# A change to a kernel

A Trainium2 kernel in raw Bass. Each change is traced through the code before it is run; then its result is given, and at the end why.

## The kernel

This version passes the check below. Parts that the changes do not touch are left out, as marked.

~~~python
import concourse.bass as bass
from concourse import mybir
from contextlib import ExitStack
F32 = mybir.dt.float32
F32R = mybir.dt.float32r
BF16 = mybir.dt.bfloat16
I32 = mybir.dt.int32
ALU = mybir.AluOpType
ACT = mybir.ActivationFunctionType
AX = mybir.AxisListType
P = 128
B, N, D = 4, 1024, 256
NIMG = 512
DP = 4
TB = N // P
T = B * TB
KC = D // P
HEADS, DH = 16, 64
INNER = HEADS * DH
PAIRS = HEADS // 2
LH = 8
LINNER = LH * DH
# ... lines 23 to 28 left out
SPLITS = T // 2 - 1
FW = -(-(KC * W1C + (HC + 1) * D) // SPLITS) * SPLITS
LN_EPS = 1e-5
MASKED = -1.0e37
LOWEST = -3.0e38
RSQRT_SEED = float(0x5F3759DF)
ROPE_BASE = 10000.0
WINDOW = 128
class Memory:
    def __init__(self, nc):
        self.nc = nc
        base = (nc.sbuf_base + 63) // 64 * 64
# ... lines 41 to 47 stand in the diff
    def place(self, at, end, *wanted):
        out = []
        for name, shape, dt in wanted:
            size = 2 if dt == BF16 else 4
            for n in shape[1:]:
                size *= n
            out.append(self.nc.alloc_sbuf_tensor_at(name, shape, dt, offset=at))
            at += (size + 31) // 32 * 32
            assert at <= end, (name, at, end)
        return out, at
def f32(ap):
    return ap.bitcast(F32)
class Count:
    def __init__(self, sem, credit):
        self.sem, self.credit = sem, credit
    def after(self, n):
        return self.sem, self.credit + n
# ... lines 65 to 68 left out
        self.eng, self.sem, self.base, self.n = eng, sem, 0, 0
# ... lines 70 to 79 left out
def rsqrt(nc, chain, out, tmp, val, steps=3):
    chain(nc.vector.tensor_scalar(out.bitcast(I32), val.bitcast(I32), -0.5, RSQRT_SEED, ALU.mult, ALU.add))
    for _ in range(steps):
        chain(nc.vector.tensor_tensor(tmp, out, out, ALU.mult))
        chain(nc.vector.scalar_tensor_tensor(tmp, tmp, -0.5, val, ALU.mult, ALU.mult))
        chain(nc.vector.scalar_tensor_tensor(out, tmp, 1.5, out, ALU.add, ALU.mult))
class Stats:
    def __init__(self, st, n, groups, mean, rstd, tmp, dev):
        self.st, self.n, self.groups, self.mean, self.rstd, self.tmp, self.dev = st, n, groups, mean, rstd, tmp, dev
    def finish(self, nc, chain):
        self.variance(nc, chain)
        self.deviation(nc, chain)
    def variance(self, nc, chain):
        n, g = self.n, self.groups
        v = self.st.rearrange("p n (g k) -> p n g k", k=3)
        mean, rstd, tmp, dev = self.mean, self.rstd, self.tmp, self.dev
        chain(nc.vector.tensor_reduce(rstd, v[:, :, :, 1], AX.X, ALU.add))
        chain(nc.vector.tensor_scalar(mean, rstd, 1.0 / g, None, ALU.mult))
        chain(nc.vector.tensor_tensor(dev, v[:, :, :, 1], mean.unsqueeze(2).to_broadcast([P, n, g]), ALU.subtract))
        chain(nc.vector.tensor_tensor(dev, dev, dev, ALU.mult))
        chain(nc.vector.tensor_reduce(tmp, dev, AX.X, ALU.add))
        chain(nc.vector.tensor_reduce(rstd, v[:, :, :, 2], AX.X, ALU.add))
        chain(nc.vector.tensor_scalar(rstd, rstd, 1.0 / D, LN_EPS, ALU.mult, ALU.add))
        chain(nc.vector.scalar_tensor_tensor(dev[:, :, 0], tmp, 1.0 / g, rstd, ALU.mult, ALU.add))
    def deviation(self, nc, chain):
        rsqrt(nc, chain, self.rstd, self.tmp, self.dev[:, :, 0])
STATS_STEPS = 8 + 10
def tok_phase(nc, s, mem, K, A):
# ... lines 108 to 110 left out
    (xin, xth, xtl), _ = mem.place(mem.x, mem.const,
# ... lines 112 to 114 left out
    (wh, wl, ws, wrow), _ = mem.place(mem.tail, mem.end,
                                      ("tok_w_hi", [P, NC, D], F32R), ("tok_w_lo", [P, NC, D], F32R),
                                      ("tok_ws", [P, KC, D], F32), ("tok_wrow", [P, D * DP], F32))
    (wraw, bgrest, bgpart), _ = mem.place(mem.wb, mem.wa, ("tok_w_raw", [P, NC, D], F32),
                                          ("tok_bias_rest", [3, INNER], F32), ("tok_bias_part", [3, INNER], BF16))
    assert B == 4 and JT >= KC, "one of the four weight matrices of the attention is split a batch"
    x_t = A.x.rearrange("b (j p) i d -> b j p (i d)", p=P)
    with nc.Block() as block:
        @block.sync
        def _(sp):
            sp.dma_start(K.ident[:], A.ident).then_inc(s.ident.sem, 16)
            sp.dma_start(ws[:], A.tok_ws.rearrange("(c p) i -> p c i", p=P)).then_inc(s.tok_ws.sem, 16)
            sp.dma_start(wrow[:], A.tok_w.rearrange("(a o) d -> a (o d)", a=1).to_broadcast([P, D * DP])
                         ).then_inc(s.tok_wrow.sem, 16)
            with sp.Fori(0, B) as b:
                for j in range(JT):
                    sp.wait_ge(*s.tok_xt.room(2 * (JT * b + j) + 1, 2 * JT))
                    sp.dma_start(xin[:, j:j + 1, :], x_t[bass.ds(b, 1), j].rearrange("b p c -> p b c")
                                 ).then_inc(s.tok_in[j].sem, 16)
                sp.dma_start(K.H[:, bass.ds(TB * b + JT, TB - JT), :], A.txt.rearrange("b (j p) c -> p (b j) c", p=P)
                             [:, bass.ds((TB - JT) * b, TB - JT), :]).then_inc(s.txt_in.sem, 16)
            sp.wait_ge(*s.txt_in.after(16 * B))
        @block.scalar
        def _(act):
# ... lines 139 to 145 left out
            def take(b, j):
                act.wait_ge(*s.tok_mm.after(JT * b + j + 1))
                nc.scalar.activation(K.H[:, bass.ds(TB * b + j, 1), :], ps[:, 4 + j % 2:5 + j % 2, 0:D],
                                     ACT.Copy).then_inc(s.tok_h.sem, 1)
            with act.Fori(0, B) as b:
                for j in range(JT):
# ... lines 152 to 158 left out
                    if j >= JT - KC:
                        c = j - (JT - KC)
                        act.wait_ge(*s.attn_w.after(16 * len(K.attn_raw)))
                        nc.scalar.activation(K.attn_wh[:, bass.ds(b, 1), c], K.attn_wraw[:, bass.ds(b, 1), c],
# ... lines 163 to 165 left out
        def _(dve):
            chain = Chain(dve, s.bias.sem)
            rest, part, rows = bgrest, bgpart, K.attn_bgrows
            dve.wait_ge(*s.bias_in.after(16))
            dve.wait_ge(*s.ident.after(16))
            def bias_row(k):
                chain(nc.vector.tensor_copy(part[:], rest[:]))
                if k == 0:
                    chain(nc.vector.tensor_scalar(rows[:], part[:], K.ident[0:3, 0:1], None, ALU.mult))
                else:
                    chain(nc.vector.scalar_tensor_tensor(rows[:], part[:], K.ident[0:3, k:k + 1], rows[:],
                                                         ALU.mult, ALU.add))
                if k < 2:
                    chain(nc.vector.tensor_tensor(rest[:], rest[:], part[:], ALU.subtract))
# ... lines 180 to 184 left out
            for d in range(DP):
                for c in range(KC):
                    last = nc.vector.tensor_tensor(wraw[:, d * KC + c, :], ps[:, 6, c * D:(c + 1) * D],
                                                   wr[:, :, d], ALU.mult)
                last.then_inc(s.tok_wraw.sem, 1)
            bias_row(2)
            for d in range(DP):
                dve.wait_ge(*s.tok_whi.after(d + 1))
                w = slice(d * KC, (d + 1) * KC)
                nc.vector.tensor_tensor(wl[:, w], wraw[:, w], f32(wh[:, w]), ALU.subtract).then_inc(s.tok_wlo.sem, 1)
            with dve.Fori(0, B) as b:
                for j in range(JT):
                    for half in range(2):
                        dve.wait_ge(*s.tok_hi.after(2 * (JT * b + j) + half + 1))
                        nc.vector.tensor_tensor(
# ... lines 200 to 202 left out
                            ALU.subtract).then_inc(s.tok_lo.sem, 1)
# ... lines 204 to 210 left out
        def _(pe):
            pe.wait_ge(*s.ident.after(16))
# ... lines 213 to 242 left out
def attention_phase(nc, s, mem, K, A):
    ps = K.ps
    H = K.H
# ... lines 246 to 252 left out
    (xth, xtl, th, og), _ = mem.place(
        mem.x, mem.const, ("attn_xT_hi", [P, KC, N], F32R), ("attn_xT_lo", [P, KC, N], F32R),
        ("attn_tanh", [P, 2, INNER], F32), ("attn_out", [P, 2, INNER], F32))
    (ks, vs, kv, oth, otl), _ = mem.place(
        mem.wb, mem.wa, ("attn_k", [P, 2, INNER], F32), ("attn_v", [P, 2, PAIRS, VC], F32),
        ("attn_kv", [P, PAIRS, OC], F32), ("attn_oT_hi", [P, PAIRS, P], F32R),
        ("attn_oT_lo", [P, PAIRS, P], F32R))
    (qt, ex, xn, o1, ones, mean, rs, tmp, dev, st, z, zd), _ = mem.place(
        mem.tail, mem.end, ("attn_qT", [P, PAIRS, 2 * P], F32), ("attn_exp", [P, 2, 512], F32),
        ("attn_xn", [P, 2, D], F32), ("attn_o1", [P, 2, 384], F32),
        ("attn_ones", [3, P], BF16), ("attn_mean", [P, TB], F32), ("attn_rstd", [P, TB], F32),
        ("attn_tmp", [P, TB], F32), ("attn_dev", [P, TB, 2], F32), ("attn_stats", [P, TB, 6], F32),
        ("attn_z", [P, 6], F32), ("attn_den", [P, 6], F32))
    bgrows = K.attn_bgrows
    AB, OB, TF, TH = 32, 24, 32, 24
    def t_fill(b, u, k):
        return 8 + TF * b + 8 * (u - 1) + k
    def t_hi(b, u, k):
        return 8 + TH * b + 6 * (u - 1) + k
    with nc.Block() as block:
        @block.sync
        def _(sp):
            for dst, src in K.ffn_consts:
                sp.dma_start(dst, src, allow_slow_non_contiguous=True).then_inc(s.consts_in.sem, 16)
            sp.wait_ge(*s.zeroed.after(1))
            sp.dma_start(A.scratch[0:1, :], K.zrow[:]).then_inc(s.consts_in.sem, 16)
            sp.wait_ge(*s.consts_in.after(16 * (len(K.ffn_consts) + 1)))
        @block.gpsimd
        def _(pool):
            nc.gpsimd.memset(K.zrow[:], 0.0).then_inc(s.zeroed.sem, 1)
# ... lines 283 to 286 left out
            nc.gpsimd.tensor_tensor(wol[:], woraw[:], f32(woh[:]), ALU.subtract).then_inc(s.attn_wo_lo.sem, 1)
        @block.scalar
        def _(act):
# ... lines 290 to 307 left out
            def ot_hi(b, u, which):
                act.wait_ge(*s.attn_t_full.after(t_fill(b, u, 2) if which else t_fill(b, u, -3)))
                for half in range(2):
                    k = 3 * which + half
                    act.wait_ge(*s.attn_t_full.after(t_fill(b, u, k) + 1))
                    nc.scalar.activation(oth[:, 4 * half:4 * half + 4, :].rearrange("p c t -> p (c t)"),
                                         ps[:, 6 + k % 2], ACT.Copy).then_inc(s.attn_t_hi.sem, 1)
            with act.Fori(0, B) as b:
# ... lines 316 to 324 left out
                for u in range(TB // 2):
# ... lines 326 to 335 left out
                    if u:
                        for w in range(2):
                            xt_hi(6 + w, 2 * u - 2 + w, t_hi(b, u, 4 + w), t_fill(b, u, 6 + w))
# ... lines 339 to 341 left out
                for w in range(2):
                    xt_hi(6 + w, 2 * u - 2 + w, t_hi(b, u, 4 + w), t_fill(b, u, 6 + w))
        @block.vector
        def _(dve):
            chain = Chain(dve, s.attn_dve.sem)
            def stats(tile, j):
                return nc.vector.bn_stats(st[:, j, :], H[:, tile, :])
            norm = Stats(st[:], TB, 2, mean[:], rs[:], tmp[:], dev[:])
            def normalise(tile, j):
                nc.vector.tensor_scalar(xn[:, j % 2], H[:, tile, :], mean[:, j:j + 1], rs[:, j:j + 1],
                                        ALU.subtract, ALU.mult).then_inc(s.attn_xn.sem, 1)
            def xt_lo(t_bank, tile, hi_n):
                dve.wait_ge(*s.attn_t_hi.after(hi_n + 1))
                cols = slice(tile * P, (tile + 1) * P)
                nc.vector.tensor_tensor(xtl[:, :, cols], ps[:, t_bank, 0:D].rearrange("p (c t) -> p c t", c=KC),
                                        f32(xth[:, :, cols]), ALU.subtract).then_inc(s.attn_t_done.sem, 1)
# ... lines 358 to 360 left out
            norm.finish(nc, chain)
# ... lines 362 to 375 left out
            def ot_lo(b, u, which):
                for half in range(2):
                    dve.wait_ge(*s.attn_t_hi.after(t_hi(b, u, 2 * which + half) + 1))
                    m = slice(4 * half, 4 * half + 4)
                    nc.vector.tensor_tensor(otl[:, m, :].rearrange("p c t -> p (c t)"), ps[:, 6 + (3 * which + half) % 2],
                                            f32(oth[:, m, :].rearrange("p c t -> p (c t)")),
                                            ALU.subtract).then_inc(s.attn_t_done.sem, 1)
            def residual(b, u, which):
                dve.wait_ge(*s.attn_t_full.after(t_fill(b, u, 3 * which + 2) + 1))
                tile = H[:, bass.ds(TB * b + 2 * u - 2 + which, 1), :]
                nc.vector.tensor_tensor(tile, ps[:, 6 + which % 2:7 + which % 2, 0:D], tile, ALU.add).then_inc(s.attn_t_done.sem, 1)
            def gated(b, n, *groups):
                for g in groups:
# ... lines 389 to 392 left out
                    chain(nc.vector.tensor_scalar(zd[:, 0:2 * w].rearrange("p (m e) -> p m e", e=2), out[:, :, P:OC],
                                                  1e-6, 2.0 * DH ** 0.5, ALU.max, ALU.mult))
                    chain(nc.vector.reciprocal(z[:, 0:2 * w], zd[:, 0:2 * w]))
                    zb = z[:, 0:2 * w].rearrange("p (m e) -> p m e", e=2).unsqueeze(3).to_broadcast([P, w, 2, DH])
                    chain(nc.vector.tensor_tensor(o1[:, g % 2, 0:w * P].rearrange("p (m e d) -> p m e d", e=2, d=DH),
                                                  out[:, :, 0:P].rearrange("p m (e d) -> p m e d", e=2), zb, ALU.mult))
                    if g == 0:
                        dve.wait_ge(*s.attn_b_done.after(AB * b + 16 + 2 * n + 2))
                    nc.vector.scalar_tensor_tensor(og[:, n % 2, m0 * P:m1 * P], th[:, n % 2, m0 * P:m1 * P], 1.0,
                                                   o1[:, g % 2, 0:w * P], ALU.add, ALU.mult).then_inc(s.attn_o.sem, 1)
# ... lines 403 to 405 left out
            with dve.Fori(0, B) as b:
                chain.rebase(start + PER_BATCH * b)
                dve.wait_ge(*s.attn_t_done.after(t_fill(b, 1, 0)))
                nxt = TB * ((b + 1) % B)
                for j in range(TB):
                    for half in range(2):
                        feature(AB * b + 2 * j + half, half, ks[:, j % 2, half * HALF:(half + 1) * HALF])
                    last = stats(bass.ds(nxt + j, 1), j)
                chain(last)
                norm.finish(nc, chain)
                dve.wait_ge(*s.attn_kv_mm.after(TB * b + TB))
                for g, (m0, m1) in enumerate(GROUPS):
                    acc = ps[:, 4 + g, 0:(m1 - m0) * VC].rearrange("p (m c) -> p m c", c=VC)
                    for e in range(2):
                        r = slice(e * DH, (e + 1) * DH)
                        nc.vector.tensor_copy(kv[r, m0:m1, e * DH:(e + 1) * DH], acc[r, :, e * DH:(e + 1) * DH])
                        last = nc.vector.tensor_copy(kv[r, m0:m1, P + e:P + e + 1], acc[r, :, P:VC])
                last.then_inc(s.attn_kv.sem, 1)
                for u in range(TB // 2 + 1):
                    if u:
                        for w in range(2):
                            normalise(bass.ds(nxt + 2 * u - 2 + w, 1), 2 * u - 2 + w)
# ... lines 428 to 439 left out
                        gated(b, 2 * u, 0, 1, 2)
                        gated(b, 2 * u + 1, 0)
                    if u:
                        residual(b, u, 1)
                    if u < TB // 2:
                        gated(b, 2 * u + 1, 1)
                    if u:
                        for w in range(2):
# ... lines 448 to 453 stand in the diff
            def xt(bank, xn_n, slot, fill_n):
                pe.wait_ge(*s.attn_xn.after(xn_n + 1))
                pe.wait_ge(*s.attn_t_done.room(fill_n, 2))
                for c in range(KC):
                    last = nc.tensor.transpose(ps[:, bank, c * P:(c + 1) * P], xn[:, slot, c * P:(c + 1) * P], K.ident[:])
                last.then_inc(s.attn_t_full.sem, 1)
            for j in range(TB):
                xt(6 + j % 2, j, j % 2, j)
# ... lines 462 to 473 left out
            def kv_products(b, j):
                pe.wait_ge(*s.attn_feat.after(AB * b + 2 * j + 2))
                pe.wait_ge(*s.attn_b_done.after(AB * b + 2 * j + 2))
                for g, (m0, m1) in enumerate(GROUPS):
# ... lines 478 to 506 left out
            def out_transposes(b, u, which):
                n = 2 * (u - 1) + which
                pe.wait_ge(*s.attn_o.after(OB * b + 3 * n + 3))
                for half in range(2):
                    k = 3 * which + half
                    pe.wait_ge(*s.attn_t_done.room(t_fill(b, u, k), 2))
                    for i in range(4):
                        m = 4 * half + i
                        last = nc.tensor.transpose(ps[:, 6 + k % 2, i * P:(i + 1) * P],
                                                   og[:, which, m * P:(m + 1) * P], K.ident[:])
                    last.then_inc(s.attn_t_full.sem, 1)
            def out_products(b, u, which):
                k = 3 * which + 2
                pe.wait_ge(*s.attn_t_done.after(t_fill(b, u, k)))
# ... lines 521 to 525 left out
            with pe.Fori(0, B) as b:
                pe.wait_ge(*s.attn_t_done.after(t_fill(b, 1, 0)))
# ... lines 528 to 536 left out
                for u in range(TB // 2 + 1):
# ... lines 538 to 562 left out
                    if u:
                        for w in range(2):
                            xt(6 + w, TB * (b + 1) + 2 * u - 2 + w, w, t_fill(b, u, 6 + w))
                    if u < TB // 2:
                        outputs(b, u, 1, 2)
def wait(eng, count, n):
    if not isinstance(n, int) or n > 0:
        eng.wait_ge(*count.after(n))
def local_phase(nc, s, mem, K, A, layer):
    ps, X = K.ps, K.X
    wh, wl, woh, wol = K.qkv_h, K.qkv_l, K.wo_h, K.wo_l
    LW = KC * 3 * LINNER + LPAIRS * D
# ... lines 575 to 581 stand in the diff
        (f"l{layer}_rot", [P, 2, LINNER], F32), (f"l{layer}_qT", [P, LPAIRS, P], F32),
        (f"l{layer}_kT", [P, 2, LPAIRS, P], F32), (f"l{layer}_v", [P, 2, LINNER], F32),
        (f"l{layer}_probs", [P, LPAIRS, 4 * P], F32), (f"l{layer}_probsT", [P, 2, 4 * P], F32),
        (f"l{layer}_o", [P, LINNER], F32), (f"l{layer}_oT_hi", [P, LINNER], F32R),
        (f"l{layer}_oT_lo", [P, LINNER], F32R), (f"l{layer}_cos", [P, TB, 2, DH], F32),
        (f"l{layer}_sin", [P, TB, 2, DH], F32), (f"l{layer}_mask_even", [P, 2 * P], F32),
        (f"l{layer}_mask_odd", [P, 2 * P], F32), (f"l{layer}_mask_prev", [P, P], F32),
        (f"l{layer}_flags", [P, T // 2], F32), (f"l{layer}_negs", [P, T // 2], F32),
        (f"l{layer}_qkscale", [P, 2, DH], F32), (f"l{layer}_ss", [P, 2 * LH], F32),
# ... lines 591 to 597 stand in the diff
            rebase and rebase(None)
            step(n, n, True, n >= 1, False)
        with eng.Fori(1, T // 2) as p:
            rebase and rebase(p - 1)
            piece and piece(p - 1)
            for r in range(2):
                step(2 * p + r, r, True, True, True)
        rebase and rebase(T // 2 - 1)
        step(T, 0, False, True, True)
        step(T + 1, 1, False, False, True)
    def turn(r, k):
        return 5 + (r + k) % 2
    OT, Y, XT = 0, 1, 4
    PT = (2, 3, 5, 6)
# ... lines 612 to 623 stand in the diff
            sp.wait_ge(*s.padded.after(1))
            for dst, src in K.mlp_loads(layer):
                sp.dma_start(dst, src).then_inc(K.mlp_in.sem, 16)
            with sp.Fori(0, T // 2) as p:
                for r in range(2):
                    sp.wait_ge(*s.y_done.after(2 * p + r + 1))
                    sp.dma_start(A.scratch[bass.ds((2 * p + r) * P + 1, P), :].rearrange("(o p) c -> p o c", o=1),
                                 X[:, bass.ds(2 * p + r, 1), P:D]).then_inc(s.stored[r].sem, 16)
            for r in range(2):
                sp.wait_ge(*s.stored[r].after(16 * (T // 2)))
            sp.wait_ge(*K.mlp_in.after(16 * len(K.mlp_loads(layer)) * (layer + 1)))
        @block.gpsimd
        def _(pool):
# ... lines 637 to 640 left out
            nc.gpsimd.memset(xt[:, 1].bitcast(F32), 0.0).then_inc(s.set.sem, 1)
            def window(t):
# ... lines 643 to 647 left out
                r = rot[:].rearrange("p a (h d) -> p (a h) d", d=DH)
                nc.gpsimd.tensor_tensor(r, r, rn[:].unsqueeze(2).to_broadcast([P, 2 * LH, DH]),
                                        ALU.mult).then_inc(s.rotated.sem, 1)
            with pool.Fori(0, 2) as t:
                window(t)
            with pool.Fori(1, T // 2) as p:
                window(2 * p)
                pool.wait_ge(*s.ffn_hi.after(p))
                piece = bass.ds((FW // SPLITS) * (p - 1), FW // SPLITS)
                nc.gpsimd.tensor_tensor(K.w_l[:, piece], K.w_raw[:, piece], f32(K.w_h[:, piece]), ALU.subtract)
                window(2 * p + 1)
        @block.scalar
        def _(act):
            if layer == 0:
                act.wait_ge(*K.local_in.after(16 * len(K.local_loads(layer))))
                for piece in PIECES:
                    nc.scalar.activation(K.local_h[:, piece], K.local_raw[:, piece], ACT.Copy).then_inc(s.w_hi.sem, 1)
# ... lines 665 to 669 left out
            def exps(t, pair):
                wait(act, s.negmax, 2 * t + pair // 2 + 1)
                for e in range(2):
                    h = 2 * pair + e
                    v = pm[:, pair, e * 2 * P:(e + 1) * 2 * P]
                    last = nc.scalar.activation(v, v, ACT.Exp, bias=nb[:, h:h + 1], scale=8.0,
                                                accum_out=rsum[:, h:h + 1])
# ... lines 677 to 680 left out
            def step(n, r, a, b, c):
# ... lines 682 to 688 left out
                if b:
                    for k, dst in enumerate((qt[:], kt[:, 1 - r])):
# ... lines 691 to 707 left out
                    nc.scalar.activation(vv[:, r], ps[:, 2], ACT.Copy).then_inc(s.v_done.sem, 1)
            def ffn_piece(k):
                act.wait_ge(*K.mlp_in.after(16 * len(K.mlp_loads(layer)) * (layer + 1)))
                piece = bass.ds((FW // SPLITS) * k, FW // SPLITS)
                nc.scalar.activation(K.w_h[:, piece], K.w_raw[:, piece], ACT.Copy).then_inc(s.ffn_hi.sem, 1)
            x_hi(0, 0, turn(1, XT))
            schedule(act, step, piece=ffn_piece)
        @block.vector
# ... lines 716 to 738 stand in the diff
                chain(nc.vector.tensor_tensor(lo, ps[:, bank, 0:D].rearrange("p (c w) -> p c w", c=KC), f32(hi),
                                              ALU.subtract))
                flag = 1.0 if r else flags[:, bass.ds(t // 2 if isinstance(t, int) else x_lo.pair, 1)]
                nc.vector.tensor_scalar(xt[:, r, :, XW - 1:XW], f32(xt[:, 1 - r, :, 2 * XW - 3:2 * XW - 2]), flag, None,
                                        ALU.mult).then_inc(s.x_done.sem, 1)
            def scores(t, half, mask):
                wait(dve, s.scored, 2 * t + half + 1)
                nc.vector.memset(idle[:], 0.0)
                for h in range(4 * half, 4 * half + 4):
                    pair, e, at = h // 2, h % 2, h // 2 % 2 * 2 * P
                    last = nc.vector.tensor_tensor_reduce(
                        pm[:, pair, e * 2 * P:(e + 1) * 2 * P], ps[:, 3 + e, at:at + 2 * P],
                        mask[:], 1.0, LOWEST, ALU.add, ALU.max, mx[:, h:h + 1])
# ... lines 752 to 754 left out
                nc.vector.tensor_scalar(nb[:, h], mx[:, h], -8.0, None, ALU.mult).then_inc(s.negmax.sem, 1)
            def normalise(dst, t):
                tile = bass.ds(t, 1)
                return nc.vector.tensor_scalar(dst, K.H[:, tile], mean[:, tile], rs[:, tile], ALU.subtract, ALU.mult)
            def x_copy(t, r):
                tile = bass.ds(t, 1)
                if layer == 0:
                    last = normalise(xc[:, r:r + 1], t)
                else:
                    last = nc.vector.tensor_scalar(xc[:, r:r + 1], X[:, tile], 1.0, None, ALU.mult)
                last.then_inc(s.x_copied.sem, 1)
            def step(n, r, a, b, c):
                if a:
                    x_copy((n + 1) % T, 1 - r)
                    if layer == 0:
                        normalise(X[:, bass.ds(n, 1)], n)
                mask = mask_o if r == 0 else mask_e
                if b and r == 1:
                    p = (n - 1) // 2 if isinstance(n, int) else step.pair
                    chain(nc.vector.tensor_scalar(mask_e[:, P:2 * P], prev[:], negs[:, bass.ds(p, 1)], None, ALU.add))
                if a:
                    wait(dve, s.squared, n + 1)
                    wait(dve, s.summed, n)
                    w = bass.ds(n % TB, 1)
                    q = ps[:, 0:2].rearrange("p a (h d) -> p a h d", d=DH)
                    cw = cos[:, w].rearrange("p o a d -> p a o d").to_broadcast([P, 2, LH, DH])
                    nc.vector.tensor_tensor(t1[:].rearrange("p a (h d) -> p a h d", d=DH), q, cw, ALU.mult)
                    t2v = t2[:].rearrange("p a (h d) -> p a h d", d=DH)
                    for e in range(2):
                        here, there = slice(e * HF, (e + 1) * HF), slice((1 - e) * HF, (2 - e) * HF)
                        sw = sin[:, w, :, here].rearrange("p o a d -> p a o d").to_broadcast([P, 2, LH, HF])
                        last = nc.vector.tensor_tensor(t2v[:, :, :, here], q[:, :, :, there], sw, ALU.mult)
                    last.then_inc(s.turned.sem, 1)
                if c:
                    wait(dve, s.o_hi, n - 1)
                    nc.vector.tensor_tensor(otl[:], ps[:, turn(r, OT)], f32(oth[:]), ALU.subtract).then_inc(s.o_done.sem, 1)
                if b:
                    scores(n - 1, 0, mask)
                if c:
                    wait(dve, s.y_full, n - 1)
                    tile = X[:, bass.ds(n - 2, 1), :]
                    nc.vector.tensor_tensor(tile, ps[:, turn(r, Y):turn(r, Y) + 1, 0:D], tile, ALU.add).then_inc(s.y_done.sem, 1)
                if a:
                    chain(nc.vector.tensor_reduce(ss[:], sq[:].rearrange("p a (h d) -> p (a h) d", d=DH), AX.X, ALU.add))
                if b:
                    scores(n - 1, 1, mask)
                if a:
                    x_lo(n + 1, 1 - r, turn(r, XT))
                    wait(dve, s.rotated, n)
                    chain(nc.vector.tensor_scalar(ss[:], ss[:], 1e-24, None, ALU.max))
                    rsqrt(nc, chain, rn[:], tmp[:], ss[:])
                    dve.sem_inc(s.rnorm.sem, 1)
                if b:
                    wait(dve, s.o_full, n)
                    chain(nc.vector.reciprocal(rinv[:], rsum[:]))
                    nc.vector.tensor_tensor(osb[:].rearrange("p (h d) -> p h d", d=DH),
# ... lines 811 to 817 stand in the diff
                    chain.rebase(chain.base + chain.n)
                elif isinstance(p, int):
                    assert 2 * chain.n == 2 * PER_PAIR, (chain.n, PER_PAIR)
                    chain.rebase(marks[0] + PER_PAIR * p)
                else:
                    marks.append(chain.base + chain.n)
                    chain.rebase(marks[0] + PER_PAIR * p)
                    step.pair = p + 1
                    x_lo.pair = p + 2 - (p + 2) // (T // 2) * (T // 2) if isinstance(p, int) else (p + 2) % (T // 2)
# ... lines 827 to 829 left out
        def _(pe):
            def x_t(t, r, bank):
                wait(pe, s.x_copied, t + 1)
                for c in range(KC):
                    last = nc.tensor.transpose(ps[:, bank, c * P:(c + 1) * P],
                                               xc[:, r, c * P:(c + 1) * P], K.ident[:])
# ... lines 836 to 843 left out
            def score(t, half):
                for pair in (2 * half, 2 * half + 1):
                    for e in range(2):
                        rows, at = slice(e * DH, (e + 1) * DH), pair % 2 * 2 * P
# ... lines 848 to 850 left out
            def probs_t(t, pair, r):
                wait(pe, s.exped, 4 * t + pair + 1)
                for k in range(4):
                    last = nc.tensor.transpose(ps[:, turn(r, PT[pair]), k * P:(k + 1) * P],
                                               pm[:, pair, k * P:(k + 1) * P], K.ident[:])
                last.then_inc(s.p_t.sem, 1)
            def values(t, pair):
                wait(pe, s.p_done, 4 * t + pair + 1)
                for e in range(2):
                    h = 2 * pair + e
                    for w in range(2):
                        last = nc.tensor.matmul(ps[:, 7, h * DH:(h + 1) * DH],
                                                pt[:, pair % 2, (2 * e + w) * P:(2 * e + w + 1) * P],
                                                vv[:, w, h * DH:(h + 1) * DH], start=(w == 0), stop=(w == 1))
                if pair == LPAIRS - 1:
                    last.then_inc(s.o_full.sem, 1)
            def step(n, r, a, b, c):
# ... lines 868 to 873 left out
                if c:
                    wait(pe, s.o_norm, n - 1)
                    for m in range(LPAIRS):
                        last = nc.tensor.transpose(ps[:, turn(r, OT), m * P:(m + 1) * P], osb[:, m * P:(m + 1) * P],
                                                   K.ident[:])
                    last.then_inc(s.o_t.sem, 1)
                if b:
                    wait(pe, s.rotated, n)
                    wait(pe, s.masked, 2 * t)
                    for k in range(2):
                        for m in range(LPAIRS):
                            last = nc.tensor.transpose(ps[:, 3 + k, m * P:(m + 1) * P], rot[:, k, m * P:(m + 1) * P],
                                                       K.ident[:])
# ... lines 887 to 921 left out
            if layer == 0:
                pe.wait_ge(*s.w_lo.after(len(PIECES)))
            schedule(pe, step)
def mlp_phase(nc, s, mem, K, A, layer, last_layer):
# ... lines 926 to 929 left out
    NG = T // G
    C = HC + 1
    n = f"m{layer}_"
    (sh, hn, hf, nh, nl, gl, uf, uh, ul, xb, st, mean, rs, tmp, dev), _ = mem.place(
        K.mlp_end, mem.end, (n + "shifted", [P, 2, G, P], F32), (n + "hn", [P, G, D], F32),
# ... lines 935 to 937 left out
        (n + "mean", [P, G], F32), (n + "rstd", [P, G], F32), (n + "tmp", [P, G], F32), (n + "dev", [P, G, 4], F32))
# ... lines 939 to 945 left out
    with nc.Block() as block:
        @block.sync
        def _(sp):
            sp.dma_start(sh[:, 0], A.scratch[0:GT, :].rearrange("(j p) c -> p j c", p=P)).then_inc(s.sh_in[0].sem, 16)
            if not last_layer:
                for dst, src in K.local_loads(layer + 1):
                    sp.dma_start(dst, src).then_inc(K.local_in.sem, 16)
            with sp.Fori(0, NG // 2) as p:
                for r in range(2):
                    g = 2 * p + r
                    sp.wait_ge(*s.normed.room(g + 1, 2))
                    sp.dma_start(sh[:, 1 - r], A.scratch[bass.ds((g + 1) % NG * GT, GT), :]
                                 .rearrange("(j p) c -> p j c", p=P)).then_inc(s.sh_in[1 - r].sem, 16)
            if last_layer:
                out = A.out.rearrange("b (j p) c -> p (b j) c", p=P)
                with sp.Fori(0, NG // 2) as p:
                    for r in range(2):
                        sp.wait_ge(*s.y_done.after(G * (2 * p + r) + G))
                        sp.dma_start(out[:, bass.ds(G * (2 * p + r), G), :], X[:, bass.ds(G * (2 * p + r), G), :]
                                     ).then_inc(s.stored[r].sem, 16)
                for r in range(2):
                    sp.wait_ge(*s.stored[r].after(16 * (NG // 2)))
            for r in range(2):
                sp.wait_ge(*s.sh_in[r].after(16 * (NG // 2 + 1 - r)))
            if not last_layer:
                sp.wait_ge(*K.local_in.after(16 * len(K.local_loads(layer)) * (layer + 2)))
        @block.gpsimd
        def _(pool):
            with pool.Fori(0, NG) as g:
                if not last_layer:
                    pool.wait_ge(*s.local_hi.after(g + 1))
                    piece = bass.ds(K.local_piece * g, K.local_piece)
# ... lines 978 to 983 left out
                if last_layer:
                    pool.wait_ge(*s.based.after(2 * g + 1))
                    nc.gpsimd.tensor_tensor(xb[:], xb[:], K.H[:, tiles], ALU.add).then_inc(s.based.sem, 1)
        @block.scalar
        def _(act):
# ... lines 989 to 996 left out
            def group(g, r):
                for c in range(C):
# ... lines 999 to 1001 left out
                    if c < HC:
                        nc.scalar.activation(gl[:, c % 2], ps[:, bank + 1], ACT.Gelu,
                                             bias=K.b1[:, layer, HC + c:HC + c + 1]).then_inc(s.gelu.sem, 1)
                    else:
                        nc.scalar.activation(gl[0:HR, c % 2], ps[GR:GR + HR, bank], ACT.Gelu,
                                             bias=K.b1[GR:GR + HR, layer, 2 * HC:2 * HC + 1]).then_inc(s.gelu.sem, 1)
                    hidden_hi(c, C * g + c)
                    if c == 2 and not last_layer:
                        act.wait_ge(*K.local_in.after(16 * len(K.local_loads(layer)) * (layer + 2)))
                        piece = bass.ds(K.local_piece * g, K.local_piece)
# ... lines 1012 to 1018 left out
        def _(dve):
# ... lines 1020 to 1033 left out
            def normalise(g, r, tiles=range(G)):
                first = G * (g % NG)
                for j in tiles:
                    nc.vector.tensor_scalar(hn[:, j:j + 1, 0:P], X[:, bass.ds(first + j, 1), 0:P], mean[:, j:j + 1],
                                            rs[:, j:j + 1], ALU.subtract, ALU.mult)
                    last = nc.vector.tensor_scalar(hn[:, j, P:D], sh[:, r, j], mean[:, j:j + 1], rs[:, j:j + 1],
                                                   ALU.subtract, ALU.mult)
                if j == G - 1:
                    last.then_inc(s.normed.sem, 1)
            def scaled(count):
                for c in range(KC):
                    dve.wait_ge(*s.n_t.after(KC * count + c + 1))
                    nc.vector.tensor_scalar(hf[:, c], ps[:, 6 + c], K.lg[:, layer, c:c + 1], K.lb[:, layer, c:c + 1],
                                            ALU.mult, ALU.add).then_inc(s.hf.sem, 1)
            def normed_lo(r, count):
                for c in range(KC):
                    dve.wait_ge(*s.n_hi.after(KC * count + c + 1))
                    nc.vector.tensor_tensor(nl[:, r, c], hf[:, c], f32(nh[:, r, c]), ALU.subtract).then_inc(s.n_lo.sem, 1)
            def hidden(c, at):
                bank, rows, col = 2 * (c % 2), rest(c), c if c < HC else 2 * HC
                dve.wait_ge(*s.gelu.after(at + 1))
                nc.vector.scalar_tensor_tensor(uf[rows, c % 2], ps[rows, bank], K.b1[rows, layer, col:col + 1],
                                               gl[rows, c % 2], ALU.add, ALU.mult).then_inc(s.u.sem, 1)
                dve.wait_ge(*s.u_hi.after(at + 1))
                nc.vector.tensor_tensor(ul[rows, c % 2], uf[rows, c % 2], f32(uh[rows, c % 2]),
                                        ALU.subtract).then_inc(s.u_lo.sem, 1)
            def residual(g):
                dve.wait_ge(*s.w2_done.after(C * (g + 1)))
                dve.wait_ge(*s.based.after((2 if last_layer else 1) * (g + 1)))
                for j in range(G):
                    nc.vector.tensor_tensor(X[:, bass.ds(G * g + j, 1)], ps[:, 4 + j // 2:5 + j // 2, j % 2 * D:(j % 2 + 1) * D],
# ... lines 1065 to 1084 left out
            norm.finish(nc, chain)
# ... lines 1086 to 1099 left out
        def _(pe):
            def transposes(count):
                pe.wait_ge(*s.normed.after(count + 1))
                pe.wait_ge(*s.hf.after(KC * count))
                for c in range(KC):
                    for j in range(G):
                        last = nc.tensor.transpose(ps[:, 6 + c, j * P:(j + 1) * P], hn[:, j, c * P:(c + 1) * P], K.ident[:])
# ... lines 1107 to 1144 left out
class TokCounts:
    def __init__(self, count):
        self.ident = count("ident")
# ... lines 1148 to 1164 left out
class AttentionCounts:
    def __init__(self, count):
# ... lines 1167 to 1175 left out
        self.attn_t_done = count("attn_t_done", 2)
        self.attn_a_full = count("attn_a_full")
        self.attn_exp = count("attn_exp")
        self.attn_feat = count("attn_feat", 2)
        self.attn_b_full = count("attn_b_full")
        self.attn_b_done = count("attn_b_done", 2)
        self.attn_kv_mm = count("attn_kv_mm", 2)
        self.attn_kv = count("attn_kv")
        self.attn_o_full = count("attn_o_full")
        self.attn_o = count("attn_o", 4)
class LocalCounts:
# ... lines 1187 to 1192 stand in the diff
        self.summed = count("summed")
        self.rnorm = count("rnorm")
        self.rotated = count("rotated")
        self.set = count("set")
        self.ffn_hi = count("ffn_hi")
        self.w_hi = count("w_hi")
        self.x_t = count("x_t")
        self.x_hi = count("x_hi")
# ... lines 1201 to 1214 left out
        self.w_lo = count("w_lo")
# ... lines 1216 to 1243 left out
class Arrays:
    def __init__(self, aps, out, scratch):
# ... lines 1246 to 1262 left out
        self.flags = aps["flags"]
        self.ident = aps["ident"]
        self.mask_cur = aps["mask_cur"]
        self.mask_prev = aps["mask_prev"]
        self.negs = aps["negs"]
# ... lines 1268 to 1273 left out
def build(nc, names, aps, out, debug=""):
    mem = Memory(nc)
    ctx = ExitStack()
    with ctx:
        credited = []
        def count(name, credit=0):
            c = Count(ctx.enter_context(nc.semaphore("s_" + name)), credit)
            if credit:
                credited.append(c)
            return c
        K = Kept()
        tok_s, attention_s = TokCounts(count), AttentionCounts(count)
        local_s = [LocalCounts(lambda name, credit=0: count(f"l{layer}_{name}", credit)) for layer in range(2)]
        mlp_s = [MlpCounts(lambda name, credit=0: count(f"m{layer}_{name}", credit)) for layer in range(2)]
        A = Arrays(dict(zip(names, aps)), out,
# ... lines 1289 to 1299 stand in the diff
        (K.attn_wraw,), at = mem.place(mem.wa + 4 * KC * INNER * 4, mem.tail, ("attn_w_raw", [P, 4, KC, INNER], F32))
        (K.attn_woraw,), _ = mem.place(at + PAIRS * D * 4, mem.tail, ("attn_wo_raw", [P, PAIRS, D], F32))
        K.attn_raw = [(K.attn_wraw[:, n], w.rearrange("(c p) n -> p c n", p=P))
                      for n, w in enumerate((A.attn_Wq, A.attn_Wk, A.attn_Wv, A.attn_Wg))]
        K.attn_raw.append((K.attn_woraw[:], A.attn_Wo.rearrange("(m p) n -> p m n", p=P)))
        K.attn_bias = (A.attn_bg.rearrange("(a n) -> a n", a=1).to_broadcast([3, INNER]))
        F = HC * P
        K.ffn_consts = [(K.b2[:], A.ffn_b2.rearrange("(a l) n -> a l n", a=1).to_broadcast([P, 2, D]))]
        for layer in range(2):
            b1 = A.ffn_b1[layer:layer + 1]
            K.ffn_consts += [
                (K.b1[:, layer, 0:HC], b1[:, 0:F].rearrange("a (c p) -> p (a c)", p=P)),
                (K.b1[:, layer, HC:2 * HC], b1[:, HID:HID + F].rearrange("a (c p) -> p (a c)", p=P)),
                (K.b1[0:HR, layer, 2 * HC:2 * HC + 1], b1[:, F:HID].rearrange("a p -> p a")),
                (K.b1[GR:GR + HR, layer, 2 * HC:2 * HC + 1], b1[:, HID + F:2 * HID].rearrange("a p -> p a")),
                (K.lg[:, layer], A.ffn_ln_g[layer:layer + 1].rearrange("a (c p) -> p (a c)", p=P)),
                (K.lb[:, layer], A.ffn_ln_b[layer:layer + 1].rearrange("a (c p) -> p (a c)", p=P))]
        QW, LW = KC * 3 * LINNER, KC * 3 * LINNER + LPAIRS * D
        (K.local_h, K.local_l), _ = mem.place(mem.wb, mem.wa, ("local_w_hi", [P, LW], F32R), ("local_w_lo", [P, LW], F32R))
        (K.local_raw,), _ = mem.place(mem.wb + LW * 4, mem.wa, ("local_w_raw", [P, LW], F32))
        K.qkv_h, K.qkv_l, K.qkv_raw = (w[:, 0:QW].rearrange("p (c n) -> p c n", c=KC)
                                       for w in (K.local_h, K.local_l, K.local_raw))
        K.wo_h, K.wo_l, K.wo_raw = (w[:, QW:LW].rearrange("p (m n) -> p m n", n=D)
                                    for w in (K.local_h, K.local_l, K.local_raw))
        K.local_piece = LW // (T // 4)
        (K.w_h, K.w_l), K.mlp_end = mem.place(mem.wa, mem.tail, ("ffn_w_hi", [P, FW], F32R), ("ffn_w_lo", [P, FW], F32R))
        (K.w_raw,), _ = mem.place(mem.wa + FW * 4, mem.tail, ("ffn_w_raw", [P, FW], F32))
# ... lines 1327 to 1330 left out
        K.w1_h, K.w1_l, K.w1_raw = w1_of(K.w_h), w1_of(K.w_l), w1_of(K.w_raw)
        K.w2_h, K.w2_l, K.w2_raw = w2_of(K.w_h), w2_of(K.w_l), w2_of(K.w_raw)
        def local_loads(layer):
            return [(K.qkv_raw[:, c], A.ffn_wqkv[layer, c * P:(c + 1) * P, :]) for c in range(KC)] + [
                (K.wo_raw[:], A.ffn_wo[layer].rearrange("(m p) n -> p m n", p=P))]
        def mlp_loads(layer):
            w1 = A.ffn_w1[layer].rearrange("(c p) n -> p c n", p=P)
            F = HC * P
            return [(K.w1_raw[:, :, 0:F], w1[:, :, 0:F]), (K.w1_raw[:, :, F:2 * F], w1[:, :, HID:HID + F]),
                    (K.w1_raw[:, :, 2 * F:2 * F + HR], w1[:, :, F:HID]),
                    (K.w1_raw[:, :, 2 * F + GR:W1C], w1[:, :, HID + F:2 * HID]),
                    (K.w2_raw[:, 0:HC, :], A.ffn_w2[layer, 0:F].rearrange("(c p) n -> p c n", p=P)),
                    (K.w2_raw[0:HR, HC, :], A.ffn_w2[layer, F:HID])]
        K.local_loads, K.mlp_loads = local_loads, mlp_loads
        K.local_in, K.mlp_in = count("local_in"), count("mlp_in")
        with nc.Block() as block:
            @block.gpsimd
            def _(pool):
                for c in credited:
                    pool.sem_inc(c.sem, c.credit)
        tok_phase(nc, tok_s, mem, K, A)
        if debug != 'tok':
            attention_phase(nc, attention_s, mem, K, A)
        if debug not in ('tok', 'attn'):
            for layer in range(1 if debug in ('loc0', 'mlp0') else 2):
                local_phase(nc, local_s[layer], mem, K, A, layer)
                if debug == 'loc0':
                    break
                mlp_phase(nc, mlp_s[layer], mem, K, A, layer, layer == 1)
        if debug == "":
            return
        res = K.H if debug in ('tok', 'attn') else K.X
        with nc.Block() as block:
            @block.sync
            def _(sp):
                with nc.semaphore("s_out") as so:
                    sp.dma_start(out.rearrange("b (j p) c -> p (b j) c", p=P), res[:]).then_inc(so, 16)
                    sp.wait_ge(so, 16)
def arrays(inputs):
# ... lines 1370 to 1373 left out
    out["ident"] = np.eye(P, dtype=np.float32)
    half = np.arange(0, DH, 2, dtype=np.float32)
    t = np.arange(N, dtype=np.float32)
    freqs = t[:, None] * (1.0 / ROPE_BASE ** (half / DH)).astype(np.float32)[None, :]
    base = (half + 0.4 * DH) / (1.4 * DH)
    scale = base[None, :].astype(np.float32) ** ((t - N // 2) / (WINDOW // 2))[:, None].astype(np.float32)
    c, sn = np.cos(freqs), np.sin(freqs)
    both = lambda a, b: np.concatenate([a, b], 1)
    cos = np.stack([both(c * scale, c * scale), both(c / scale, c / scale)], 1)
    sin = np.stack([both(-sn * scale, sn * scale), both(-sn / scale, sn / scale)], 1)
    for name, table in (("rope_cos", cos), ("rope_sin", sin)):
        out[name] = np.ascontiguousarray(table.reshape(TB, P, 2, DH).transpose(1, 0, 2, 3).astype(np.float32))
    i, j = np.arange(P)[:, None], np.arange(P)[None, :]
    out["mask_prev"] = np.where(i > j, MASKED, 0.0).astype(np.float32)
    out["mask_cur"] = np.where(i < j, MASKED, 0.0).astype(np.float32)
    first = np.arange(T // 2) % (TB // 2) == 0
    out["flags"] = np.tile(np.where(first, 0.0, 1.0).astype(np.float32), (P, 1))
    out["negs"] = np.tile(np.where(first, MASKED, 0.0).astype(np.float32), (P, 1))
    return out
def kernel(**inputs):
# ... lines 1394 to 1398 left out
    aps = [nc.dram_tensor(name, a.shape, mybir.dt.from_np(a.dtype), kind="ExternalInput").ap()
# ... lines 1400 to 1404 left out
~~~

## The check

Each version is built for the chip and then run in the instruction-level simulator with its race detector on. The run must end, and the outputs must be finite and agree with the reference within bounds. A version can fail by a data race, a semaphore race, a deadlock, NaN or inf, wrong values, a read of memory that it has not written, or a refusal by the build. The simulator fills memory that was never written with NaN and refuses most reads of bytes that still belong to an earlier tile.

## Change 1, to the kernel above

~~~diff
--- before.py
+++ after.py
@@ -41,7 +41,7 @@
         self.h = base
         self.x = self.h + T * D * 4
         self.const = self.x + T * D * 4
-        self.wb = self.const + 5312
+        self.wb = self.const + 6080
         self.wa = self.wb + 32768
         self.tail = self.wa + 81920
         self.end = nc.sbuf_usable_end
@@ -448,6 +448,11 @@
                             xt_lo(6 + w, 2 * u - 2 + w, t_hi(b, u, 4 + w))
                     if u < TB // 2:
                         gated(b, 2 * u + 1, 2)
+                    if u:
+                        dve.wait_ge(*s.attn_t_done.after(t_fill(b, u, 5) + 1))
+                        for w in range(2):
+                            tile = bass.ds(TB * b + 2 * u - 2 + w, 1)
+                            nc.vector.bn_stats(K.h_stats[:, tile], H[:, tile])
                 assert chain.n == PER_BATCH, (chain.n, PER_BATCH)
         @block.tensor
         def _(pe):
@@ -575,7 +580,7 @@
     PIECES = [slice(i, i + LW // 4) for i in range(0, LW, LW // 4)]
     XW = P + 2
     (idle, xc, xt, sq, t1, t2, rot, qt, kt, vv, pm, pt, osb, oth, otl, cos, sin, mask_e, mask_o, prev, flags, negs, qks,
-     ss, rn, tmp, mx, nb, rsum, rinv, mean, rs, st, tmp32, dev), _ = mem.place(
+     ss, rn, tmp, mx, nb, rsum, rinv, mean, rs, tmp32, dev), _ = mem.place(
         K.mlp_end, mem.end,
         (f"l{layer}_idle", [P, 1], F32), (f"l{layer}_x", [P, 2, D], F32), (f"l{layer}_xT", [P, 2, 2, 2 * XW], F32R), (f"l{layer}_sq", [P, 2, LINNER], F32),
         (f"l{layer}_t1", [P, 2, LINNER], F32), (f"l{layer}_t2", [P, 2, LINNER], F32),
@@ -591,7 +596,7 @@
         (f"l{layer}_rnorm", [P, 2 * LH], F32), (f"l{layer}_tmp", [P, 2 * LH], F32),
         (f"l{layer}_max", [P, LH], F32), (f"l{layer}_negmax", [P, LH], F32), (f"l{layer}_rowsum", [P, LH], F32),
         (f"l{layer}_rowinv", [P, LH], F32), (f"l{layer}_mean", [P, T], F32),
-        (f"l{layer}_rstd", [P, T], F32), (f"l{layer}_stats", [P, T, 6], F32),
+        (f"l{layer}_rstd", [P, T], F32),
         (f"l{layer}_tmp32", [P, T], F32), (f"l{layer}_dev", [P, T, 2], F32))
     def schedule(eng, step, rebase=None, piece=None):
         for n in (0, 1):
@@ -612,12 +617,13 @@
     with nc.Block() as block:
         @block.sync
         def _(sp):
+            sp.dma_start(flags[:], A.flags).then_inc(s.flags_in.sem, 16)
             if layer == 0:
                 for dst, src in K.local_loads(layer):
                     sp.dma_start(dst, src).then_inc(K.local_in.sem, 16)
             for dst, src in ((cos[:], A.rope_cos), (sin[:], A.rope_sin), (prev[:], A.mask_prev),
                              (mask_o[:, P:2 * P], A.mask_cur), (mask_e[:, 0:P], A.mask_cur),
-                             (mask_o[:, 0:P], A.mask_prev), (flags[:], A.flags), (negs[:], A.negs),
+                             (mask_o[:, 0:P], A.mask_prev), (negs[:], A.negs),
                              (qks[:, 0, :], A.ffn_q_scale[layer:layer + 1].to_broadcast([P, DH])),
                              (qks[:, 1, :], A.ffn_k_scale[layer:layer + 1].to_broadcast([P, DH]))):
                 sp.dma_start(dst, src).then_inc(s.const_in.sem, 16)
@@ -716,23 +722,8 @@
         def _(dve):
             chain = Chain(dve, s.dve.sem)
             if layer == 0:
-                for t in range(T):
-                    last = nc.vector.bn_stats(st[:, t, :], K.H[:, t, :])
-                chain(last)
-                Stats(st[:], T, 2, mean[:], rs[:], tmp32[:], dev[:]).finish(nc, chain)
-                for k, piece in enumerate(PIECES):
-                    dve.wait_ge(*s.w_hi.after(k + 1))
-                    nc.vector.tensor_tensor(K.local_l[:, piece], K.local_raw[:, piece], f32(K.local_h[:, piece]),
-                                            ALU.subtract).then_inc(s.w_lo.sem, 1)
-            dve.wait_ge(*s.const_in.after(160))
-            nc.vector.tensor_tensor(cos[:], cos[:], qks[:].unsqueeze(1).to_broadcast([P, TB, 2, DH]), ALU.mult)
+                Stats(K.h_stats[:], T, 2, mean[:], rs[:], tmp32[:], dev[:]).finish(nc, chain)
             HF = DH // 2
-            for e in range(2):
-                last = nc.vector.tensor_tensor(sin[:, :, :, e * HF:(e + 1) * HF], sin[:, :, :, e * HF:(e + 1) * HF],
-                                               qks[:, :, (1 - e) * HF:(2 - e) * HF].unsqueeze(1)
-                                               .to_broadcast([P, TB, 2, HF]), ALU.mult)
-            chain(last)
-            dve.wait_ge(*s.set.after(1))
             def x_lo(t, r, bank):
                 wait(dve, s.x_hi, t + 1)
                 hi, lo = (xt[:, r, k, :].rearrange("p (c w) -> p c w", w=XW)[:, :, 0:P] for k in (0, 1))
@@ -811,7 +802,21 @@
                                             ps[:, 7].rearrange("p (h d) -> p h d", d=DH),
                                             rinv[:].unsqueeze(2).to_broadcast([P, LH, DH]), ALU.mult).then_inc(s.o_norm.sem, 1)
             x_copy(0, 0)
+            if layer == 0:
+                for k, piece in enumerate(PIECES):
+                    dve.wait_ge(*s.w_hi.after(k + 1))
+                    nc.vector.tensor_tensor(K.local_l[:, piece], K.local_raw[:, piece], f32(K.local_h[:, piece]),
+                                            ALU.subtract).then_inc(s.w_lo.sem, 1)
+            dve.wait_ge(*s.set.after(1))
+            dve.wait_ge(*s.flags_in.after(16))
             x_lo(0, 0, turn(1, XT))
+            dve.wait_ge(*s.const_in.after(144))
+            nc.vector.tensor_tensor(cos[:], cos[:], qks[:].unsqueeze(1).to_broadcast([P, TB, 2, DH]), ALU.mult)
+            for e in range(2):
+                last = nc.vector.tensor_tensor(sin[:, :, :, e * HF:(e + 1) * HF], sin[:, :, :, e * HF:(e + 1) * HF],
+                                               qks[:, :, (1 - e) * HF:(2 - e) * HF].unsqueeze(1)
+                                               .to_broadcast([P, TB, 2, HF]), ALU.mult)
+            chain(last)
             marks = []
             def rebase(p):
                 if p is None:
@@ -1187,6 +1192,7 @@
     def __init__(self, count):
         self.padded = count("padded")
         self.const_in = count("const_in")
+        self.flags_in = count("flags_in")
         self.y_done = count("y_done")
         self.turned = count("turned")
         self.qk_t = count("qk_t", 1)
@@ -1289,11 +1295,12 @@
                    nc.dram_tensor("shifted", [N * B + 1, P], F32, kind="Internal").ap())
         K.ps = ctx.enter_context(nc.psum_tensor("ps", [P, 8, 512], F32))
         (K.H, K.X), _ = mem.place(mem.h, mem.const, ("h", [P, T, D], F32), ("x", [P, T, D], F32))
-        (K.ident, K.b1, K.b2, K.lg, K.lb, K.zrow, K.attn_bgrows), _ = mem.place(
+        (K.ident, K.b1, K.b2, K.lg, K.lb, K.zrow, K.attn_bgrows, K.h_stats), _ = mem.place(
             mem.const, mem.wb, ("ident", [P, P], F32),
             ("ffn_b1", [P, 2, 2 * HC + 1], F32), ("ffn_b2", [P, 2, D], F32), ("ffn_ln_g", [P, 2, KC], F32),
             ("ffn_ln_b", [P, 2, KC], F32), ("zero_row", [1, P], F32),
-            ("attn_bgrows", [3, INNER], BF16))
+            ("attn_bgrows", [3, INNER], BF16),
+            ("h_stats", [P, T, 6], F32))
         (K.attn_wh, K.attn_wl, K.attn_woh, K.attn_wol), _ = mem.place(
             mem.wa, mem.tail, ("attn_w_hi", [P, 4, KC, INNER], F32R), ("attn_w_lo", [P, 4, KC, INNER], F32R),
             ("attn_wo_hi", [P, PAIRS, D], F32R), ("attn_wo_lo", [P, PAIRS, D], F32R))
~~~

### Trace

1. Hunks in order.
 - `Memory`: `self.wb = self.const + 6080`, so wb, wa and tail move up 768 bytes.
 - Attention DVE: for u ≥ 1, a wait on `attn_t_done` and two `bn_stats` from `H` into `K.h_stats`.
 - Local placement: `st` and its `l{layer}_stats` entry are removed.
 - Local sync: `flags` is loaded first on new `flags_in`, and leaves the `const_in` list.
 - Local DVE head: 32 `bn_stats`, one `chain(last)`, the w_lo loop, cos/sin scaling and the `set` wait are removed; Stats reads `K.h_stats`.
 - Local DVE after `x_copy(0, 0)`: the w_lo loop, waits on `set` and `flags_in`, `x_lo`, then `const_in.after(144)` and the scaling.
 - `LocalCounts`: `flags_in`. `build`: `h_stats` [P,32,6] F32 in the const region.

2. Does the const region hold the new tile? T = 32, so h_stats is 32·6·4 = 768 bytes. Others: ident 512, b2 2048, lg 32, lb 32, zrow 512, bgrows 2048, a sum of 5184. b1 is 8·(2·HC+1), rounded to 32; HC is in left-out lines, but the old limit of 5312 bounded it at 128. Total ≤ 5184+128+768 = 6080, exactly the new size at worst. It fits.

3. Do the shifted regions fit? wb..wa and wa..tail keep their sizes. Relative to base, tail is 65536+6080+32768+81920 = 186304; the Trainium skill gives about 208 KiB usable (212992), leaving about 26688 less base. Tok tail with NC = 8 (inferred from `wraw` index d·KC+c): 8192+8192+2048+4096 = 22528. That leaves about 4160 less base, and `sbuf_base` is not printed. Attention tail: 8192+4096+2048+3072+256+96+64+192+64 = 18080, with room. Local lost 768 of start space and 768 of contents, so its end is unchanged. The MLP list is partly unseen; from mlp_end it has the same 73 KB order of room as local's roughly 64 KB list, and its largest visible tiles are of 4 KB. No overflow appears.

4. Does the new wait cover both residuals? `t_fill(b,u,5)` = 8+32b+8(u−1)+5. `residual(b,u,1)` waits for fill 3·1+2 = 5 and increments `attn_t_done`. Increments seen: `ot_lo`, `residual`, `xt_lo`, all on DVE, one per fill: 0,1 (ot_lo 0), 2 (residual 0), 3,4 (ot_lo 1), 5 (residual 1), 6,7 (xt_lo). At b=0,u=1 the wait asks 8+5+1 = 14 plus credit 2, which residual(0,1,1) supplies. b=2,u=3: 8+64+16+6 = 94. b=3,u=4: 8+96+24+6 = 134; the whole sequence ends at 136. The ot_lo calls lie in left-out lines 428 to 439, but PE's fills alternate banks 6 and 7 with `room(...,2)` or, for fills 2 and 5, `after(t_fill(b, u, k))`, which need each drained in order.

5. Could a different increment meet that wait? The Trainium skill states that the VectorE queue is strict FIFO, and the incrementers are one engine's completions, so value 16 is reached by residual(0,1,1) and never by a later xt_lo first. Can it deadlock? Both the residual and the two xt_lo increments stand ahead of the wait in DVE's own stream, and the value asked is below what they produce. It always passes.

6. Is H final at that point? The tiles are 8b+2u−2+w, the very tiles of residual 0 and 1. u = 1..4, w = 0..1 gives 0..7 per batch and 32 in all. Later uses in this phase, `stats(nxt+j)` and `normalise(nxt+...)`, only read H. At b=3, nxt = 0 reads batch 0 again without writing. Local and MLP only read K.H. So the numbers equal those of the removed loop.

7. Operands: `H[:, tile]` is [P,1,256] and `K.h_stats[:, tile]` is [P,1,6], F32, SBUF, both from partition 0. The existing call reads a [P,1,256] input too but writes [P,6]; the new output carries a unit dimension. The count is 6 either way, and 256 elements are one group of bn_stats. A strict shape comparison in the builder would be the only objection; nothing printed shows one.

8. Does the PER_BATCH assertion break? The new bn_stats do not go through `chain`, so `chain.n` is untouched. In local, the prologue's chain steps drop by one, yet `rebase(None)` does `chain.rebase(chain.base + chain.n)` and `marks[0]` is taken from the live count. No constant depends on the prologue.

9. Who orders the unsignalled bn_stats of tiles 30 and 31 before local's `tensor_reduce(rstd, v[:, :, :, 1])`? They have no `then_inc`, and a same-engine read-after-write on DVE is unsafe by itself, as the Trainium skill warns. Between them lies the end of one `nc.Block()` and the start of another. The kernel relies on that boundary for completion across engines: tok's SP waits for `txt_in`, and attention's DVE reads the loaded tiles of `H` in the next block with no wait on it. Since that version passed the race detector, the boundary orders engines across it, and it likely waits for completion rather than issue. The statistics are covered likewise.

10. Stats itself: every step is chained, ending in `rs`, so `x_copy(0, 0)` sees settled `mean` and `rs`. In layer 1 it reads X, complete from the MLP block. No constants are needed there.

11. Constants: the list now has cos, sin, prev, three mask pieces, negs, two qks = 9 loads, 9·16 = 144. Matches. `flags_in` gets one load, 16, on its own semaphore, so no partial fills mix. Another waiter for 160 would have to be in left-out lines; flags, masks and cos are used only on DVE in what is printed.

12. `x_lo(0,0,6)`: needs x_hi 1; then flags[:,0:1] (waited), and xt[:,1], memset by pool and waited through `set`. Both waits come before it.

13. Deadlock among the moved parts? DVE: x_copied, then w_hi waits, then x_lo. ACT's w_hi needs only local_in, from SP with no wait before it. PE needs x_copied and w_lo, and DVE issues both before it waits for x_hi. Whichever order PE uses, x_hi comes. Pool's memset precedes its windows. SP's `padded` wait comes after all const loads, so 144 is reachable.

14. Does PE starting earlier expose anything? After x_done, PE fills banks 0..2, ACT squares, while DVE scales cos/sin. DVE's first reads of cos, sin, negs and prev are in step 0 or 1, after the scaling's `chain(last)`. The first cos multiply precedes the chained sin ones in the same FIFO. `mask_e[:, P:2P]` is written at n=1, disjoint from the DMA and after 144. w_lo still precedes PE's schedule. The in-place `local_l` over `local_raw` sees all ACT reads of a piece done through w_hi.

15. Weighing: the change adds two more semaphores (one per layer). The riskiest access is the cross-phase read of `K.h_stats`, closed by the block boundary of step 9, with its source ordered by `dve.wait_ge(*s.attn_t_done.after(t_fill(b, u, 5) + 1))`. Residual doubts are the unseen const_in waiters and the [P,1,6] output shape. The forecast is a pass.

Verdict before the run: it passes the check (chance of passing: 88 in 100).

### Result

The version passed the check.

## Why change 1 passed

A near version failed with a data race:

~~~text
RaceCondition: Single-core race (core 0)
READ(l0_flags_3545) without proper synchronization with prior op WRITE(l0_flags_3545) that updates s_l0_const_in to 112, but this READ only waited on s_l0_const_in >= 0. The prior op is SDMA packets on HWDGE queue of SP (qSPDynamicHW) engines 0,1,2,3,4,5,6,7,8,9,10,11,12,13,14,15 (#46 on engine 0).
Prior Instruction I-3571 :  SP DMACopy out=[dt.float32@l0_flags_3545_set:[[16, 128], [1, 16]]] in=[dt.float32@flags_set:[[16, 128], [1, 16]]] queue=qSPDynamicHW mode=Copy oob_is_err=True cce_op=AluOpType.bypass single_packet=False ant_dge_precooked=True  update:S[s_l0_const_in]+=16
[cut]
~~~

From that version to this one:

~~~diff
--- before.py
+++ after.py
@@ -618,4 +618,5 @@
         @block.sync
         def _(sp):
+            sp.dma_start(flags[:], A.flags).then_inc(s.flags_in.sem, 16)
             if layer == 0:
                 for dst, src in K.local_loads(layer):
@@ -623,5 +624,5 @@
             for dst, src in ((cos[:], A.rope_cos), (sin[:], A.rope_sin), (prev[:], A.mask_prev),
                              (mask_o[:, P:2 * P], A.mask_cur), (mask_e[:, 0:P], A.mask_cur),
-                             (mask_o[:, 0:P], A.mask_prev), (flags[:], A.flags), (negs[:], A.negs),
+                             (mask_o[:, 0:P], A.mask_prev), (negs[:], A.negs),
                              (qks[:, 0, :], A.ffn_q_scale[layer:layer + 1].to_broadcast([P, DH])),
                              (qks[:, 1, :], A.ffn_k_scale[layer:layer + 1].to_broadcast([P, DH]))):
@@ -808,6 +809,7 @@
                                             ALU.subtract).then_inc(s.w_lo.sem, 1)
             dve.wait_ge(*s.set.after(1))
+            dve.wait_ge(*s.flags_in.after(16))
             x_lo(0, 0, turn(1, XT))
-            dve.wait_ge(*s.const_in.after(160))
+            dve.wait_ge(*s.const_in.after(144))
             nc.vector.tensor_tensor(cos[:], cos[:], qks[:].unsqueeze(1).to_broadcast([P, TB, 2, DH]), ALU.mult)
             for e in range(2):
@@ -1191,4 +1193,5 @@
         self.padded = count("padded")
         self.const_in = count("const_in")
+        self.flags_in = count("flags_in")
         self.y_done = count("y_done")
         self.turned = count("turned")
~~~

The easiest place to break is the moved `x_lo(0, 0, turn(1, XT))`. With r = 0 and t = 0 it multiplies by `flags[:, bass.ds(0, 1)]`, and it now stands before the wait on `const_in`, which used to come first as `dve.wait_ge(*s.const_in.after(160))` and covered all ten loads. Here `dve.wait_ge(*s.flags_in.after(16))` directly precedes the call, and the one load of `flags` increments that semaphore alone.

The near version lacked this. In its list `flags` was the seventh load, so its increment took `s_l0_const_in` to 7·16 = 112, the number in the message. The message gives the reader's wait as `>= 0`, meaning none. The printed part does not show the reading instruction, but in the printed code `flags` is read only in `x_lo`, and `x_lo(0, 0, turn(1, XT))` is the only such call ahead of the wait on `const_in`.

The deciding rule is in the DMA skill page: data has landed only once the full completion increment has arrived, and when loads in flight share a semaphore, an intermediate count does not show which of them has landed. A wait for 112 on the shared semaphore would therefore not prove that `flags` had landed. The nine remaining loads give 9·16 = 144, matching `dve.wait_ge(*s.const_in.after(144))`, which precedes the scaling of `cos` and `sin`.

The trace in hindsight. The forecast was right. Step 12 decided it: it lists what `x_lo(0,0,6)` reads and finds the waits on `flags_in` and `set` before it; step 11 supplies 9·16 = 144 and the separate semaphore. Steps 2 and 3 rest on sizes not printed (HC, the MLP list, `sbuf_base`), and steps 4, 9 and 14 lean partly on left-out lines. The pass settles for the checker the doubts about space, the [P,1,6] output of `bn_stats`, other waiters on `const_in`, and the statistics carried across the block boundary. It settles nothing about the chip.

To carry over. When a call is moved ahead of a wait that covered a batch of DMA loads, list every loaded tensor the call reads and find for each, before it, a full-count wait, by the engine itself or passed on to it by a signal: on a semaphore of its own, or for the total of all the loads that can have been issued by then on the semaphore they share.
